# Gated linear attention over token groups, then a routed mixture of experts

A Trainium2 kernel in raw Bass, and a series of changes to it. Each change is traced through the code, then its result is given.

The tokens are handled in 16 groups of 512, one `attention_block` per group, and a second phase runs the experts. Within a block the tensor engine interleaves the eight levels of two head pairs (`both(c, l)`) with projections and transposes called items, which alternate between the two `PJ` banks. The scalar engine takes most items out of PSUM, the vector engine masks, scales and accumulates states, and gpsimd computes the roots, query products and gate products. A block also finishes the preceding group's output (`output_product`, `add_residual`) and normalizes the coming group, whose values rotate through the two slots of `X1`. Hand-written semaphores with counted waits order the engines.

## The inputs

The reference program's inputs, by name, type and shape:

~~~text
L0_attn_x: float32 [8, 1024, 128]
L0_attn_Wq: float32 [128, 512]
L0_attn_Wk: float32 [128, 512]
L0_attn_Wv: float32 [128, 512]
L0_attn_Wa: float32 [128, 512]
L0_attn_ba: float32 [512]
L0_attn_Wo: float32 [512, 128]
L0_attn_gamma: float32 [128]
L0_attn_beta: float32 [128]
L0_ffn_gate_w: float32 [8, 128]
L0_ffn_w_gate: float32 [8, 128, 176]
L0_ffn_w_up: float32 [8, 128, 176]
L0_ffn_w_down: float32 [8, 176, 128]
L0_ffn_sw_gate: float32 [128, 352]
L0_ffn_sw_up: float32 [128, 352]
L0_ffn_sw_down: float32 [352, 128]
~~~

## The kernel

This version passes the check below. Parts that the changes do not touch are left out, as marked.

~~~python
import concourse.bass as bass
from concourse import mybir
from contextlib import ExitStack
F32 = mybir.dt.float32
F32R = mybir.dt.float32r
U32 = mybir.dt.uint32
ALU = mybir.AluOpType
ACT = mybir.ActivationFunctionType
AX = mybir.AxisListType
B, SEQ, D = 8, 1024, 128
H, DH = 8, 64
P = 128
NT = 4
GT = NT * P
NG = B * SEQ // GT
NP_ = H // 2
SEQ_GROUPS = SEQ // GT
E, F, NS, TOPK, SCALE = 8, 176, 2, 2, 2.5
EF = E * F
FT = EF // P
SF = F * NS
FTILES = [(t, P) for t in range(FT)] + [(FT, P), (FT + 1, P), (FT + 2, SF - 2 * P)]
NF = len(FTILES)
LN_EPS, NORM_EPS = 1e-5, 1e-12
LEVELS = [0, 1, 2, 4, 8, 16, 32, 64]
BLOCKS = LEVELS.index(16)
BANK = {l: 1 - l % 2 for l in range(1, len(LEVELS))}
T_AT = {2: 0, 4: 256, 8: 384, 16: 448, 32: 480, 64: 496, 128: 504}
class AttentionSems:
    def __init__(self, sem):
        self.link = sem("link")
        self.var_ready = sem("var_ready")
        self.rstd_ready = sem("rstd_ready")
        self.wo_done = sem("wo_done")
        self.wo_read = sem("wo_read")
        self.proj_done = sem("proj_done")
        self.act_evac = sem("act_evac")
        self.sq_read = sem("sq_read")
        self.rn_ready = sem("rn_ready")
        self.v_scaled = sem("v_scaled")
        self.q_one = sem("q_one")
        self.t_ready = sem("t_ready")
        self.x1_ready = sem("x1_ready")
        self.xhat_ready = sem("xhat_ready")
        self.xt_done = sem("xt_done")
        self.xn_tmp = sem("xn_tmp")
        self.xh_ready = sem("xh_ready")
        self.xl_ready = sem("xl_ready")
        self.lv_done = sem("lv_done")
        self.merged = sem("merged")
        self.placed = sem("placed")
        self.q_up = sem("q_up")
        self.q_last = sem("q_last")
        self.k_up = sem("k_up")
        self.carried = sem("carried")
        self.kv_done = sem("kv_done")
        self.s_step = sem("s_step")
        self.within_done = sem("within_done")
        self.o_done = sem("o_done")
        self.ot_ready = sem("ot_ready")
        self.xh2_ready = sem("xh2_ready")
        self.xt2_ready = sem("xt2_ready")
        self.all = [self.link, self.var_ready, self.rstd_ready, self.wo_done, self.wo_read, self.proj_done, self.act_evac,
                    self.sq_read, self.rn_ready, self.v_scaled, self.q_one, self.t_ready, self.x1_ready, self.xhat_ready,
                    self.xt_done, self.xn_tmp, self.xh_ready, self.xl_ready, self.lv_done, self.merged, self.placed, self.q_up, self.q_last, self.k_up,
                    self.carried, self.kv_done, self.s_step, self.within_done, self.o_done, self.ot_ready,
                    self.xh2_ready, self.xt2_ready]
class MoeSems:
    def __init__(self, sem):
        self.link = sem("link")
        self.var_ready = sem("var_ready")
        self.rstd_ready = sem("rstd_ready")
        self.exp_in = sem("exp_in")
        self.exp_done = sem("exp_done")
        self.wh_ready = sem("wh_ready")
        self.routed = sem("routed")
        self.xhat_ready = sem("xhat_ready")
        self.xt_done = sem("xt_done")
        self.ct_done = sem("ct_done")
# ... lines 80 to 92 left out
    def __init__(self, engine, sem):
        self.engine, self.sem, self.n = engine, sem, 0
# ... lines 95 to 98 left out
class Norms:
    def __init__(self, nc, s, st, mv, ve, rs, half):
        self.nc, self.s, self.st, self.mv, self.ve, self.rs, self.half = nc, s, st, mv, ve, rs, half
    def statistics(self, link, lane, src):
        nc, s = self.nc, self.s
        for t in range(NT):
            last = nc.vector.bn_stats(self.st[:, lane, t, :], src(t))
        link(last)
        for t in range(NT):
            last = nc.vector.bn_aggr(self.mv[:, lane, t, :], self.st[:, lane, t, :])
        link(last)
        nc.vector.tensor_scalar(self.ve[:, lane, :], self.mv[:, lane, :, 1], LN_EPS, None, ALU.add).then_inc(s.var_ready, 1)
    def roots(self, pool, counted, lanes):
        pool.wait_ge(self.s.var_ready, counted)
        n, lanes = len(lanes) * NT, slice(lanes[0], lanes[-1] + 1)
        self.nc.gpsimd.tensor_tensor(self.rs[:, lanes, :].rearrange("p l t -> p (l t)"), self.ve[:, lanes, :].rearrange("p l t -> p (l t)"),
                                     self.half[:, 0:n], ALU.pow).then_inc(self.s.rstd_ready, 1)
    def apply(self, v, lane, n, src, dst):
        v.wait_ge(self.s.rstd_ready, n)
        for t in range(NT):
            last = self.nc.vector.tensor_scalar(dst(t), src(t), self.mv[:, lane, t, 0:1], self.rs[:, lane, t:t + 1], ALU.subtract, ALU.mult)
        return last
    def __call__(self, v, link, n, src, dst, lane=0):
        self.statistics(link, lane, src)
        return self.apply(v, lane, n, src, dst)
def build(nc, x, Wq, Wk, Wv, Wa, ba, Wo, gamma, beta, gate_w, w_gate, w_up, w_down, sw_gate, sw_up, sw_down,
# ... lines 125 to 128 left out
    with top:
        def sbuf(ctx, name, shape, dt=F32):
            return ctx.enter_context(nc.sbuf_tensor(name, shape, dt))
        def sem(name):
            return top.enter_context(nc.semaphore(name))
        def clear(engine, used):
            for s in used.all:
                engine.sem_clear(s)
        X = sbuf(top, "X", [P, NG * NT, D])
        LG = sbuf(top, "LG", [P, NG * NT, E])
        ident = sbuf(top, "ident", [P, P])
        ST = sbuf(top, "ST", [P, 2, NT, 6])
        MV = sbuf(top, "MV", [P, 2, NT, 2])
        VE = sbuf(top, "VE", [P, 2, NT])
        RS = sbuf(top, "RS", [P, 2, NT])
        HALF = sbuf(top, "HALF", [P, NT * H])
        XHAT = sbuf(top, "XHAT", [P, NT, D])
        XH2 = sbuf(top, "XH2", [P, NT, D])
        OSUM = sbuf(top, "OSUM", [P, NT, D])
        XTMP = sbuf(top, "XTMP", [P, GT])
        XH = sbuf(top, "XH", [P, 2, GT], F32R)
        XL = sbuf(top, "XL", [P, 2, GT], F32R)
        load_first, load_rest, load_ffn, stored = sem("load_first"), sem("load_rest"), sem("load_ffn"), sem("stored")
        load_w, load_c = sem("load_w"), sem("load_c")
        def norms(s):
            return Norms(nc, s, ST, MV, VE, RS, HALF)
        def split3(out, wh, wl, xh, xl):
            nc.tensor.matmul(out, wl, xh, start=True, stop=False)
            nc.tensor.matmul(out, wh, xl, start=False, stop=False)
            return nc.tensor.matmul(out, wh, xh, start=False, stop=True)
        att = ExitStack()
        with att:
            WH = sbuf(att, "WH", [P, 4, H * DH], F32R)
            WL = sbuf(att, "WL", [P, 4, H * DH], F32R)
            WO = sbuf(att, "WO", [P, NP_, D])
            GW = sbuf(att, "GW", [P, E])
            BA = sbuf(att, "BA", [P, NP_])
            GB = sbuf(att, "GB", [P, 2])
            MASK = sbuf(att, "MASK", [P, 4, P], U32)
            X1 = sbuf(att, "X1", [P, 2, NT, D])
            X1N = sbuf(att, "X1N", [P, NT, D])
            Q0 = sbuf(att, "Q0", [P, 2, 2, GT])
            Q = sbuf(att, "Q", [P, NP_, 2, GT])
            K = sbuf(att, "K", [P, NP_, GT])
            KSQ = sbuf(att, "KSQ", [P, 2, GT])
            N2 = sbuf(att, "N2", [P, NT, H])
            RN = sbuf(att, "RN", [P, NT, H])
            AL = sbuf(att, "AL", [P, NP_, GT])
            TT = sbuf(att, "TT", [P, NP_, GT])
            V = sbuf(att, "V", [P, NT, H * DH])
            AT = sbuf(att, "AT", [P, 2, NT * 2, P])
            OT = sbuf(att, "OT", [P, NP_, GT])
            KTOK = sbuf(att, "KTOK", [P, 2, NT, P])
            S = sbuf(att, "S", [P, NP_, NT + 1, P])
            XT2 = sbuf(att, "XT2", [P, GT])
            RAW = Q[:, :, 0, :]
            L = [att.enter_context(nc.psum_tensor(f"L{i}", [P, 2 * NT * P], F32)) for i in range(2)]
            PJ = [att.enter_context(nc.psum_tensor(f"PJ{i}", [P, GT], F32)) for i in range(2)]
            OB = [att.enter_context(nc.psum_tensor(f"OB{i}", [P, GT], F32)) for i in range(2)]
            def take_input(act, s, got, slot):
                nc.scalar.activation(XTMP[:, :], got, ACT.Identity, scale=GB[:, 0:1], bias=GB[:, 1:2]).then_inc(s.xn_tmp, 1)
                act.wait_ge(s.xn_tmp, 1)
                nc.scalar.activation(XH[:, slot, :], XTMP[:, :], ACT.Copy).then_inc(s.xh_ready, 1)
            def input_remainder(pool, s, slot):
                pool.wait_ge(s.xh_ready, 1)
                nc.gpsimd.tensor_tensor(XL[:, slot, :], XTMP[:, :], XH[:, slot, :].bitcast(F32), ALU.subtract).then_inc(s.xl_ready, 1)
            def group_tile(g, t):
                if isinstance(g, int):
                    return X[:, g * NT + t, :]
                return X[:, bass.ds(g * NT + t, 1), :].rearrange("p o d -> p (o d)")
            def group_of(tensor, g):
                return tensor[:, bass.ds(g * NT, NT), :] if not isinstance(g, int) else tensor[:, g * NT:(g + 1) * NT, :]
            A = [AttentionSems(lambda name: sem(f"a{i}_{name}")) for i in range(2)]
            with nc.Block() as block:
# ... lines 203 to 219 left out
                def _(pool):
                    nc.gpsimd.memset(HALF[:, :], -0.5).then_inc(s.q_one, 1)
                    nc.gpsimd.memset(Q0[:, :, :, :], 0.0)
                    pool.wait_ge(s.q_one, 1)
                    norm = norms(s)
                    norm.roots(pool, 1, [0])
# ... lines 226 to 230 left out
                def _(act):
                    act.wait_ge(load_w, 4 * 16)
                    nc.scalar.activation(WH[:, :, :], RAW, ACT.Copy).then_inc(s.act_evac, 1)
                    act.wait_ge(s.xt_done, 1)
                    take_input(act, s, OB[1][:, :], 0)
                @block.tensor
                def _(pe):
                    pe.wait_ge(load_c, 7 * 16)
                    pe.wait_ge(s.xhat_ready, 1)
                    for t in range(NT):
                        last = nc.tensor.transpose(OB[1][:, t * P:(t + 1) * P], XHAT[:, t, :], ident[:, :])
                    last.then_inc(s.xt_done, 1)
                @block.vector
                def _(v):
# ... lines 245 to 247 left out
                    link(norm(v, link, 1, lambda t: group_tile(0, t), x1))
                    norm(v, link, 2, x1, lambda t: XHAT[:, t, :]).then_inc(s.xhat_ready, 1)
            FIRST = [[], [("k", 2), ("q", 2)], [("a", 2)], [("k", 3)], [("q", 3)], [("a", 3)], [("v", 0)], [("v", 1), ("v", 2), ("v", 3)]]
            BETWEEN = [("r", 0), ("r", 1), ("t", 0)]
            SECOND = [[("x", 0)], [("l", 0)], [("k", 4)], [("q", 4)], [("a", 4)], [("k", 5)], [("q", 5)], [("a", 5)]]
            END = [("n", t) for t in range(NT)] + [("r", 2), ("r", 3)]
            NEXT = [it for its in SECOND for it in its if it[0] in "kqa"] + END[:NT]
            NL = len(LEVELS)
            def attention_block(g, hf, start=False, first=False, final=False):
# ... lines 257 to 268 left out
                with nc.Block() as block:
                    @block.sync
                    def _(sp):
                        clear(sp, other)
                    @block.tensor
                    def _(pe):
                        def item(kind, n):
                            if (kind, n) not in at_item:
                                return
                            i = at_item[kind, n]
                            bank = PJ[i % 2]
                            if i >= 2:
                                pe.wait_ge(taken_sem(i - 2), taken[i - 2])
                            x = 1 - hf if kind == "n" or kind in "kqa" and n >= NP_ else hf
                            if x != hf and not start:
                                pe.wait_ge(s.xl_ready, 1)
                            if kind in "kqa":
                                w, p = "qkva".index(kind), n % NP_
                                cols = slice(p * P, (p + 1) * P)
                                last = split3(bank[:, :], WH[:, w, cols], WL[:, w, cols], XH[:, x, :], XL[:, x, :])
                            elif kind in "nv":
                                w, toks = "qkva".index("k" if kind == "n" else "v"), slice(n * P, (n + 1) * P)
                                last = split3(bank[:, :], XH[:, x, toks], XL[:, x, toks], WH[:, w, :], WL[:, w, :])
                            elif kind in "xt":
                                ready, src = (s.xh2_ready, XH2) if kind == "x" else (s.xhat_ready, XHAT)
                                pe.wait_ge(ready, 1)
                                for t in range(NT):
                                    last = nc.tensor.transpose(bank[:, t * P:(t + 1) * P], src[:, t, :], ident[:, :])
                            elif kind == "l":
                                pe.wait_ge(s.act_evac, evac("x", 0))
                                for t in range(NT):
                                    last = nc.tensor.matmul(bank[:, t * E:(t + 1) * E], XT2[:, t * P:(t + 1) * P], GW[:, :],
                                                            start=True, stop=True)
                            else:
                                pe.wait_ge(s.k_up, up(n // 2, NL - 1, n % 2))
                                for t in range(NT):
                                    last = nc.tensor.transpose(bank[:, t * P:(t + 1) * P], K[:, n, t * P:(t + 1) * P], ident[:, :])
                            last.then_inc(s.proj_done, 1)
                        def level(c, l, i):
# ... lines 308 to 312 left out
                            elif l == 1:
                                if c:
                                    pe.wait_ge(s.q_one, i + 1)
                                pe.wait_ge(s.merged, mg(c, 0, i))
                            else:
# ... lines 318 to 340 left out
                        def both(c, l):
                            level(c, l, 0)
                            level(c, l, 1)
                        def within_tiles(c, i):
                            p = 2 * c + i
                            pe.wait_ge(s.merged, mg(c, BLOCKS - 1, i))
                            pe.wait_ge(s.placed, pl(c, NL - 1, i))
                            pe.wait_ge(s.v_scaled, NT)
                            if c:
                                pe.wait_ge(s.ot_ready, i + 1)
                            elif i == 0 and not first:
                                pe.wait_ge(s.wo_read, 1)
                            for t in range(NT):
                                for h in range(2):
                                    last = nc.tensor.matmul(OB[i][h * DH:(h + 1) * DH, t * P:(t + 1) * P],
                                                            V[:, t, (2 * p + h) * DH:(2 * p + h + 1) * DH],
                                                            AT[:, i, 2 * t + h, :], start=(t == 0),
                                                            stop=(hf == 0 and t == 0), skip_group_check=True)
                            last.then_inc(s.within_done, 1)
                        def key_values(c, i):
                            p = 2 * c + i
                            pe.wait_ge(s.act_evac, evac("r", p))
                            for t in range(NT):
                                last = nc.tensor.matmul(L[i][:, t * P:(t + 1) * P], KTOK[:, i, t, :],
                                                        V[:, t, p * P:(p + 1) * P], start=True, stop=True)
                            last.then_inc(s.kv_done, 1)
# ... lines 367 to 375 left out
                                    last = nc.tensor.matmul(OB[i][h * DH:(h + 1) * DH, t * P:(t + 1) * P],
                                                            S[:, p, t, h * DH:(h + 1) * DH], Q[:, p, h, t * P:(t + 1) * P],
                                                            start=False, stop=True, skip_group_check=True)
                            last.then_inc(s.o_done, 1)
                        if start:
                            for it in items:
                                item(*it)
                            return
                        for l in range(NL):
                            both(0, l)
                            for it in FIRST[l]:
                                item(*it)
                            if l == 0 and not first:
                                output_product(s)
                        for it in BETWEEN[:2]:
                            item(*it)
                        for i in range(2):
                            within_tiles(0, i)
                        for i in range(2):
                            key_values(0, i)
                        item(*BETWEEN[2])
                        for l in range(NL):
                            both(1, l)
                            for it in SECOND[l]:
                                item(*it)
                            if l < 2:
                                from_states(0, l)
                        for t in range(NT):
                            item("n", t)
                        for i in range(2):
                            within_tiles(1, i)
                            item("r", 2 + i)
                        for i in range(2):
                            key_values(1, i)
# ... lines 410 to 412 left out
                    def _(act):
                        def item(kind, n):
                            if kind == "v" or (kind, n) not in at_item:
                                return
                            i = at_item[kind, n]
                            act.wait_ge(s.proj_done, i + 1)
                            bank = PJ[i % 2]
                            if kind == "k":
                                last = nc.scalar.activation(K[:, n % NP_, :], bank[:, :], ACT.Copy)
                            elif kind == "n":
                                if n >= 2:
                                    act.wait_ge(s.sq_read, n - 1)
                                last = nc.scalar.activation(KSQ[:, n % 2, :], bank[:, :], ACT.Square)
                            elif kind == "q":
                                if not start:
                                    act.wait_ge(s.lv_done, lv(n // 2 - 1, 0, n % 2))
                                    if n >= NP_:
                                        act.wait_ge(s.q_one, n - NP_ + 1)
                                for h in range(2):
                                    rows = slice(h * DH, (h + 1) * DH)
                                    last = nc.scalar.activation(Q0[rows, n % 2, h, :], bank[rows, :], ACT.Copy)
                            elif kind == "a":
                                p = n % NP_
                                last = nc.scalar.activation(AL[:, p, :], bank[:, :], ACT.Sigmoid, bias=BA[:, p:p + 1])
                            elif kind == "t":
                                take_input(act, s, bank[:, :], 1 - hf)
                                act.sem_inc(s.act_evac, 1)
                                return
                            elif kind == "x":
                                last = nc.scalar.activation(XT2[:, :], bank[:, :], ACT.Copy)
                            elif kind == "l":
                                last = nc.scalar.activation(group_of(LG, g - 1), bank[:, 0:NT * E].rearrange("p (t e) -> p t e", e=E), ACT.Copy)
                            else:
                                last = nc.scalar.activation(KTOK[:, n % 2, :, :].rearrange("p t k -> p (t k)"), bank[:, :], ACT.Copy)
                            last.then_inc(s.act_evac, 1)
                        def place(c, l):
                            sz = LEVELS[l]
                            for i in range(2):
                                act.wait_ge(s.lv_done, lv(c, l, i))
                                act.wait_ge(s.merged, mg(c, BLOCKS - 1, i))
                                for b in range(0, P, 2 * sz):
                                    at = BANK[l] * GT
                                    last = nc.scalar.activation(AT[b:b + sz, i, :, b + sz:b + 2 * sz],
                                                                L[i][b:b + sz, at:at + 2 * NT * sz].rearrange("p (n i) -> p n i", i=sz), ACT.Copy)
                                last.then_inc(s.placed, 1)
                        def take_outputs(c, i):
                            act.wait_ge(s.o_done, 2 * c + i + 1)
                            nc.scalar.activation(OT[:, 2 * c + i, :], OB[i][:, :], ACT.Copy).then_inc(s.ot_ready, 1)
                        def last_update(c, i):
                            p = 2 * c + i
                            act.wait_ge(s.lv_done, lv(c, NL - 1, i))
                            for t in range(NT):
                                q = Q[:, p, :, t * P + DH:(t + 1) * P]
                                last = nc.scalar.activation(q, q, ACT.Copy, scale=run_products(p, DH)[:, t, 0:1])
                            last.then_inc(s.q_last, 1)
                        if start:
                            for it in items:
                                item(*it)
                            return
                        for l in range(NL):
                            if l == 2 and not final:
                                act.wait_ge(s.x1_ready, 1)
                                if not first:
                                    act.wait_ge(s.wo_read, 1)
                                nc.scalar.activation(X1[:, 1 - hf, :, :], X1N[:, :, :], ACT.Copy)
                            if l >= BLOCKS:
                                place(0, l)
                            for it in FIRST[l]:
                                item(*it)
                        for it in BETWEEN[:2]:
                            item(*it)
                        for i in range(2):
                            last_update(0, i)
                        item(*BETWEEN[2])
                        for l in range(NL):
                            if l >= BLOCKS:
                                place(1, l)
                            for it in SECOND[l]:
                                item(*it)
                            if l < 2:
                                take_outputs(0, l)
                        for it in END[:NT]:
                            item(*it)
                        for i in range(2):
                            last_update(1, i)
                            item("r", 2 + i)
                        for i in range(2):
                            take_outputs(1, i)
                    @block.gpsimd
                    def _(pool):
                        def first_runs(p):
                            pool.wait_ge(s.act_evac, evac("a", p))
                            if p >= NP_ and not start:
                                pool.wait_ge(s.o_done, p - NP_ + 1)
                            nc.gpsimd.tensor_tensor(Q[:, p % NP_, :, :], Q0[:, p % 2, :, :],
                                                    AL[:, p % NP_, :].unsqueeze(1).broadcast_to([P, 2, GT]), ALU.mult).then_inc(s.q_one, 1)
                        def gate_products(c):
                            pair = slice(2 * c % NP_, 2 * c % NP_ + 2)
# ... lines 511 to 513 left out
                            for n, sz in enumerate((2, 4, 8, 16, 32, 64, 128)):
                                src = AL[:, pair, :] if sz == 2 else TT[:, pair, T_AT[sz // 2]:T_AT[sz // 2] + 2 * GT // sz]
                                src = src.rearrange("p n (m two) -> p n m two", two=2)
                                if n:
                                    pool.wait_ge(s.t_ready, before + n)
                                nc.gpsimd.tensor_tensor(TT[:, pair, T_AT[sz]:T_AT[sz] + GT // sz], src[:, :, :, 0],
                                                        src[:, :, :, 1], ALU.mult).then_inc(s.t_ready, 1)
                        def update(c, l, i):
                            p, sz = 2 * c + i, LEVELS[l]
                            pool.wait_ge(s.lv_done, lv(c, l, i))
                            if c and sz > 1:
                                pool.wait_ge(s.t_ready, l - 1)
                            q = Q[:, p, :, :].rearrange("p h (m two s) -> p h m two s", two=2, s=sz)[:, :, :, 1, :]
                            t = run_products(p, sz)[:, :, 0].unsqueeze(1).unsqueeze(3).broadcast_to([P, 2, GT // sz // 2, sz])
                            nc.gpsimd.tensor_tensor(q, q, t, ALU.mult).then_inc(s.q_up, 1)
                        def key_norms(t):
                            nc.gpsimd.tensor_tensor(RN[:, t, :], N2[:, t, :], HALF[:, 0:H], ALU.pow).then_inc(s.rn_ready, 1)
                        def prepare_next():
                            for p in (NP_, NP_ + 1):
# ... lines 533 to 563 left out
                    def _(v):
                        link, norm = Link(v, s.link), norms(s)
                        def squared_norms():
                            for t in range(NT):
                                v.wait_ge(s.act_evac, evac("n", t))
                                nc.vector.tensor_reduce(N2[:, t, :], KSQ[:, t % 2, :].rearrange("p (h d) -> p h d", d=DH), AX.X, ALU.add).then_inc(s.sq_read, 1)
                            v.wait_ge(s.sq_read, NT)
                            nc.vector.tensor_scalar(N2[:, :, :], N2[:, :, :], NORM_EPS ** 2, None, ALU.max)
                        def scale_values():
                            for t in range(NT):
                                v.wait_ge(s.rn_ready, t + 1)
                                i = at_item["v", t]
                                v.wait_ge(s.proj_done, i + 1)
                                nc.vector.tensor_tensor(V[:, t, :].rearrange("p (h d) -> p h d", d=DH),
                                                        PJ[i % 2][:, :].rearrange("p (h d) -> p h d", d=DH),
                                                        RN[:, t, :].unsqueeze(2).broadcast_to([P, H, DH]), ALU.mult).then_inc(s.v_scaled, 1)
                        x2, xh2 = lambda t: group_tile(g - 1, t), lambda t: XH2[:, t, :]
                        attended = lambda t: OSUM[:, t, :]
                        coming, x1 = lambda t: group_tile(g + 1, t), lambda t: X1N[:, t, :]
                        second = 1 if final else 2
                        def beside(l):
                            if not final:
                                if l == 0:
                                    norm.apply(v, 1, 1, coming, x1).then_inc(s.x1_ready, 1)
                                    v.wait_ge(s.x1_ready, 1)
                                    norm.statistics(link, 1, x1)
                                elif l == 6:
                                    norm.apply(v, 1, second, x1, lambda t: XHAT[:, t, :]).then_inc(s.xhat_ready, 1)
                            if not first:
                                if l == 0:
                                    add_residual(v, s, hf)
                                    norm.statistics(link, 0, attended)
                                elif l == 4:
                                    link(norm.apply(v, 0, second, attended, attended))
                                elif l == 5:
                                    link(nc.vector.tensor_tensor(group_of(X, g - 1), group_of(X, g - 1), OSUM[:, :, :], ALU.add))
                                    norm.statistics(link, 0, x2)
                        def levels(c):
                            for l, sz in enumerate(LEVELS):
                                for i in range(2):
                                    p = 2 * c + i
                                    v.wait_ge(s.lv_done, lv(c, l, i))
                                    if l:
                                        if c and sz > 1:
                                            v.wait_ge(s.t_ready, l - 1)
                                        k = K[:, p, :].rearrange("p (m two s) -> p m two s", two=2, s=sz)[:, :, 0, :]
                                        t = run_products(p, sz)[:, :, 1].unsqueeze(2).broadcast_to([P, GT // sz // 2, sz])
                                        nc.vector.tensor_tensor(k, k, t, ALU.mult).then_inc(s.k_up, 1)
                                    if l == 0:
                                        if c:
                                            v.wait_ge(s.within_done, i + 1)
                                        nc.vector.tensor_tensor(AT[:, i, :, :], L[i][:, :].rearrange("p (n i) -> p n i", i=P),
                                                                ident[:, :].unsqueeze(1).broadcast_to([P, 2 * NT, P]), ALU.mult).then_inc(s.merged, 1)
                                    elif l < BLOCKS:
                                        m = P // sz // 2
                                        seconds = lambda ap: ap.rearrange("p n (m two s) -> p n m two s", two=2, s=sz)[:, :, :, 1, :]
                                        got = L[i][:, BANK[l] * GT:(BANK[l] + 1) * GT].rearrange("p (n m s) -> p n m s", m=m, s=sz)
                                        mask = seconds(MASK[:, l - 1, :].unsqueeze(1)).broadcast_to([P, 2 * NT, m, sz])
                                        v.wait_ge(s.merged, mg(c, l - 1, i))
                                        nc.vector.copy_predicated(seconds(AT[:, i, :, :]), mask, got).then_inc(s.merged, 1)
                                if c == 0:
                                    beside(l)
                        def states(c):
                            for i in range(2):
                                p = 2 * c + i
                                v.wait_ge(s.kv_done, p + 1)
                                for t in range(NT):
                                    kv = L[i][:, t * P:(t + 1) * P]
                                    if t:
                                        v.wait_ge(s.s_step, p * NT + t)
                                    if t == 0 and hf == 0:
                                        ins = nc.vector.tensor_copy(S[:, p, 1, :], kv)
                                    else:
                                        ins = nc.vector.scalar_tensor_tensor(S[:, p, t + 1, :], S[:, p, t, :],
                                                                             TT[:, p, T_AT[128] + t:T_AT[128] + t + 1], kv, ALU.mult, ALU.add)
                                    ins.then_inc(s.s_step, 1)
                        if start:
                            squared_norms()
                            return
                        if hf:
                            nc.vector.tensor_copy(S[:, :, 0, :], S[:, :, NT, :]).then_inc(s.carried, 1)
                            v.wait_ge(s.carried, 1)
                        if first:
                            v.wait_ge(load_rest, 16)
                        if not final:
                            norm.statistics(link, 1, coming)
                        levels(0)
                        scale_values()
                        if not first:
                            norm.apply(v, 0, second + 1, x2, xh2).then_inc(s.xh2_ready, 1)
                        states(0)
                        levels(1)
                        if not final:
                            squared_norms()
                        states(1)
            def run_products(p, sz):
                src = AL[:, p, :] if sz == 1 else TT[:, p, T_AT[sz]:T_AT[sz] + GT // sz]
                return src.rearrange("p (m two) -> p m two", two=2)
            def output_product(s):
                for t in range(NT):
                    for p in range(NP_):
                        last = nc.tensor.matmul(OB[0][:, t * P:(t + 1) * P], OT[:, p, t * P:(t + 1) * P], WO[:, p, :],
                                                start=(p == 0), stop=(p == NP_ - 1))
                last.then_inc(s.wo_done, 1)
            def add_residual(v, s, hf):
                v.wait_ge(s.wo_done, 1)
                nc.vector.tensor_tensor(OSUM[:, :, :], OB[0][:, :].rearrange("p (t d) -> p t d", d=D), X1[:, 1 - hf, :, :], ALU.add).then_inc(s.wo_read, 1)
                v.wait_ge(s.wo_read, 1)
            def output_norm(v, link, norm, s, g):
                link(norm(v, link, 1, lambda t: OSUM[:, t, :], lambda t: OSUM[:, t, :]))
                x2 = group_of(X, g - 1)
                link(nc.vector.tensor_tensor(x2, x2, OSUM[:, :, :], ALU.add))
                norm(v, link, 2, lambda t: group_tile(g - 1, t), lambda t: XH2[:, t, :]).then_inc(s.xh2_ready, 1)
            attention_block(-1, 1, start=True)
            attention_block(0, 0, first=True)
# ... lines 679 to 682 left out
            with nc.Block() as block:
                s = A[0]
                @block.tensor
                def _(pe):
                    output_product(s)
                    pe.wait_ge(s.xh2_ready, 1)
                    for t in range(NT):
                        last = nc.tensor.transpose(PJ[0][:, t * P:(t + 1) * P], XH2[:, t, :], ident[:, :])
# ... lines 691 to 696 left out
                def _(v):
                    add_residual(v, s, 0)
                    output_norm(v, Link(v, s.link), norms(s), s, NG)
# ... lines 700 to 705 left out
                def _(act):
                    act.wait_ge(s.xt_done, 1)
                    nc.scalar.activation(XT2[:, :], PJ[0][:, :], ACT.Copy).then_inc(s.xt2_ready, 1)
                    act.wait_ge(s.proj_done, 1)
                    nc.scalar.activation(group_of(LG, NG - 1), PJ[1][:, 0:NT * E].rearrange("p (t e) -> p t e", e=E), ACT.Copy)
        moe = ExitStack()
        with moe:
            COLS = EF + SF
            GUH = sbuf(moe, "GUH", [P, 2, COLS], F32R)
            GUL = sbuf(moe, "GUL", [P, 2, COLS], F32R)
            GUR = sbuf(moe, "GUR", [P, 2, COLS])
            WD = sbuf(moe, "WD", [P, NF, D])
            CHL = sbuf(moe, "CHL", [P, NG * NT, 2 * E])
            CH = sbuf(moe, "CH", [P, NG * NT, E], F32R)
            W8 = [sbuf(moe, f"W8_{i}", [P, NG * NT, E]) for i in range(4)]
            R1 = [sbuf(moe, f"R1_{i}", [P, NG * NT, 1]) for i in range(4)]
            RANK = sbuf(moe, "RANK", [P, E])
            SELR = sbuf(moe, "SELR", [2 * E, FT, P])
            SEL = sbuf(moe, "SEL", [2 * E, FT, P], F32R)
            CT = sbuf(moe, "CT", [2 * E, 2, GT], F32R)
            SG = sbuf(moe, "SG", [P, 2, GT])
            TU = sbuf(moe, "TU", [P, 2, GT])
            HG = sbuf(moe, "HG", [P, 2, GT])
            G = [moe.enter_context(nc.psum_tensor(f"G{i}", [P, GT], F32)) for i in range(2)]
            U = [moe.enter_context(nc.psum_tensor(f"U{i}", [P, GT], F32)) for i in range(2)]
            C = [moe.enter_context(nc.psum_tensor(f"C{i}", [P, GT], F32)) for i in range(2)]
            Y = [moe.enter_context(nc.psum_tensor(f"Y{i}", [P, GT], F32)) for i in range(2)]
            M = [MoeSems(lambda name: sem(f"m{i}_{name}")) for i in range(2)]
            def norm_next(v, link, norm, s, g, n):
                norm(v, link, n, lambda t: tile_of(g, t), lambda t: XHAT[:, t, :]).then_inc(s.xhat_ready, 1)
            def tile_of(g, t):
                if isinstance(g, int):
                    return X[:, g * NT + t, :]
                return X[:, bass.ds(g * NT + t, 1), :].rearrange("p o d -> p (o d)")
            def transpose_next(pe, s, g, slot):
                pe.wait_ge(s.xhat_ready, 1)
                for t in range(NT):
                    last = nc.tensor.transpose(C[0][:, t * P:(t + 1) * P], XHAT[:, t, :], ident[:, :])
# ... lines 744 to 748 left out
            CHT = sbuf(moe, "CHT", [P, NT, 2 * E])
            def take_next_dve(v, s, slot):
                v.wait_ge(s.xt_done, 1)
                nc.vector.tensor_copy(XTMP[:, :], C[0][:, :]).then_inc(s.xtmp, 1)
            def take_next_act(act, s, slot):
                act.wait_ge(s.ct_done, 1)
                nc.scalar.activation(CT[:, slot, :], C[1][0:2 * E, :], ACT.Copy).then_inc(s.xh_ready, 1)
                act.wait_ge(s.xtmp, 1)
                nc.scalar.activation(XH[:, slot, :], XTMP[:, :], ACT.Copy).then_inc(s.xh_ready, 1)
            def take_next_pool(pool, s, slot):
                pool.wait_ge(s.xh_ready, 2)
                nc.gpsimd.tensor_tensor(XL[:, slot, :], XTMP[:, :], XH[:, slot, :].bitcast(F32), ALU.subtract)
            with nc.Block() as block:
# ... lines 762 to 813 left out
                def _(act):
# ... lines 815 to 818 left out
                    for i in range(2):
                        nc.scalar.activation(GUH[:, i, :], GUR[:, i, :], ACT.Copy).then_inc(s.wh_ready, 1)
                    take_next_act(act, s, 0)
                @block.gpsimd
# ... lines 823 to 829 left out
                def _(pe):
                    pe.wait_ge(s.routed, 1)
                    transpose_next(pe, s, 0, 0)
            def add_output(v, link, norm, s, g, hf):
                src = lambda t: Y[1 - hf][:, t * P:(t + 1) * P]
                link(norm(v, link, 1, src, lambda t: OSUM[:, t, :]))
                x2 = X[:, bass.ds((g - 1) * NT, NT), :] if not isinstance(g, int) else X[:, (g - 1) * NT:g * NT, :]
                nc.vector.tensor_tensor(x2, x2, OSUM[:, :, :], ALU.add).then_inc(s.x_final, 1)
            def store(sp, s, g):
                sp.wait_ge(s.x_final, 1)
                if isinstance(g, int):
                    sp.dma_start(y_g[:, g - 1, :, :], X[:, (g - 1) * NT:g * NT, :]).then_inc(stored, 16)
                else:
                    sp.dma_start(y_g[:, bass.ds(g - 1, 1), :, :].rearrange("p o t d -> p (o t) d"),
                                 X[:, bass.ds((g - 1) * NT, NT), :]).then_inc(stored, 16)
            def moe_block(g, hf, first=False, final=False):
                s, other = M[1 - hf], M[hf]
                with nc.Block() as block:
# ... lines 848 to 853 left out
                    def _(pe):
                        def hidden(f):
                            col, rows = f * P, FTILES[f][1]
                            cols = slice(col, col + rows)
                            if f >= 2:
                                pe.wait_ge(s.silu_done, f - 1)
                            split3(G[f % 2][0:rows, :], GUH[:, 0, cols], GUL[:, 0, cols], XH[:, hf, :], XL[:, hf, :]).then_inc(s.g_done, 1)
                            if f >= 2:
                                pe.wait_ge(s.tu_done, f - 1)
# ... lines 863 to 935 left out
                def _(v):
                    add_output(v, Link(v, s.link), norms(s), s, NG, 0)
                @block.gpsimd
                def _(pool):
                    norms(s).roots(pool, 1, [0])
# ... lines 941 to 944 left out
_INS = ["L0_attn_x", "L0_attn_Wq", "L0_attn_Wk", "L0_attn_Wv", "L0_attn_Wa", "L0_attn_ba", "L0_attn_Wo", "L0_attn_gamma",
# ... lines 946 to 960 left out
def kernel(**inputs):
# ... lines 962 to 968 left out
    for name, a in {**given, **{f"const_{n}": a for n, a in constants().items()}}.items():
        arrays[name] = a
        args.append(nc.dram_tensor(name, a.shape, _mybir.dt.from_np(a.dtype), kind="ExternalInput").ap())
    out = nc.dram_tensor("out_0", (B, SEQ, D), F32, kind="ExternalOutput").ap()
# ... lines 973 to 976 left out
~~~

## The check

Each version is built for the chip and then run in the instruction-level simulator with its race detector on. The run must end, and the outputs must be finite and agree with the reference within bounds. A version can fail by a data race (a PSUM bank conflict among them), a semaphore race, a deadlock, NaN or inf, wrong values, a read of memory that it has not written, or a refusal by the build. The simulator fills memory that was never written with NaN and refuses most reads of bytes that still belong to an earlier tile.

## Change 1, to the kernel above

~~~diff
--- before.py
+++ after.py
@@ -594,10 +594,15 @@
                                     add_residual(v, s, hf)
                                     norm.statistics(link, 0, attended)
                                 elif l == 4:
-                                    link(norm.apply(v, 0, second, attended, attended))
+                                    link(norm.apply(v, 0, 1, attended, attended))
+                                    link(nc.vector.tensor_tensor(group_of(X, g - 1), group_of(X, g - 1), OSUM[:, :, :], ALU.add))
                                 elif l == 5:
-                                    link(nc.vector.tensor_tensor(group_of(X, g - 1), group_of(X, g - 1), OSUM[:, :, :], ALU.add))
                                     norm.statistics(link, 0, x2)
+                            if not final:
+                                if l == 5:
+                                    link(norm.apply(v, 1, 1, coming, x1))
+                                elif l == 6:
+                                    norm.statistics(link, 1, x1)
                         def levels(c):
                             for l, sz in enumerate(LEVELS):
                                 for i in range(2):
@@ -650,7 +655,9 @@
                         levels(0)
                         scale_values()
                         if not first:
-                            norm.apply(v, 0, second + 1, x2, xh2).then_inc(s.xh2_ready, 1)
+                            norm.apply(v, 0, 2, x2, xh2).then_inc(s.xh2_ready, 1)
+                        if not final:
+                            norm.apply(v, 1, 2, x1, lambda t: XHAT[:, t, :]).then_inc(s.xhat_ready, 1)
                         states(0)
                         levels(1)
                         if not final:
~~~

In `beside`, the update of `X` moves to level 4, lane 1 calls of `norm.apply` and `norm.statistics` are added, `rstd_ready` counts change, and an `XHAT` write follows `scale_values`. Two things are to be checked: whether each new `rstd_ready` count covers the root its `norm.apply` reads, and whether `MV` and `RS` lane 1 hold the statistics of the tensor being normalized at each use.

The level 4 call now waits for `rstd_ready` >= 1. In a block that is not final, the lane 1 call in `beside(0)` passed that wait before `norm.statistics(link, 0, attended)` was issued, so this count by itself does not cover lane 0's root. This branch needs `not first`, so group 0's block skips it. Count 2 before the new `XHAT` write is the count level 6 already waited for.

`MV` lane 1 holds the statistics of `x1` from level 0. The level 5 call normalizes `coming` with them, a wrong value that the comparison of outputs would show.

`XHAT` is now written twice in each block that is not final. Level 6 raises `xhat_ready` to 1, and the call after `scale_values` raises it to 2. The item `("t", 0)` executes `pe.wait_ge(ready, 1)`, which level 6 satisfies. Ahead of it, `within_tiles(0, i)` waits for `v_scaled` >= 4, raised by the last instruction of `scale_values`, before the new write; `key_values` waits for `act_evac`. Nothing holds the transposes back until the second write is done. They race with it on `XHAT`, already in group 0's block.

Verdict: it fails with a data race.

Result: the version failed with a data race.

~~~text
RaceCondition: Single-core race (core 0)
READ(XHAT) without proper synchronization with prior op WRITE(XHAT) which is DVE instruction #99, but this READ is only synchronized with DVE instructions through #98.
Prior Instruction I-1188 : DVE TensorScalarPtr wait:S[a0_rstd_ready]>=2 out=[dt.float32@XHAT_set:[[512, 128], [1, 128]]] in=[dt.float32@X1N_set:[[512, 128], [1, 128]], dt.float32@MV_set+8:[[16, 128], [1, 1]], dt.float32@RS_set+4:[[8, 128], [1, 1]]] op0=AluOpType.subtract reverse0=False op1=AluOpType.mult reverse1=False apply_transpose=False is_tensor_scalar_addr=False is_scalar_tensor_tensor=False is_tensor_tensor_scan=False negate_second_output=False 
[cut]
~~~

## Change 2, to the kernel above

~~~diff
--- before.py
+++ after.py
@@ -40,7 +40,6 @@
         self.v_scaled = sem("v_scaled")
         self.q_one = sem("q_one")
         self.t_ready = sem("t_ready")
-        self.x1_ready = sem("x1_ready")
         self.xhat_ready = sem("xhat_ready")
         self.xt_done = sem("xt_done")
         self.xn_tmp = sem("xn_tmp")
@@ -61,7 +60,7 @@
         self.xh2_ready = sem("xh2_ready")
         self.xt2_ready = sem("xt2_ready")
         self.all = [self.link, self.var_ready, self.rstd_ready, self.wo_done, self.wo_read, self.proj_done, self.act_evac,
-                    self.sq_read, self.rn_ready, self.v_scaled, self.q_one, self.t_ready, self.x1_ready, self.xhat_ready,
+                    self.sq_read, self.rn_ready, self.v_scaled, self.q_one, self.t_ready, self.xhat_ready,
                     self.xt_done, self.xn_tmp, self.xh_ready, self.xl_ready, self.lv_done, self.merged, self.placed, self.q_up, self.q_last, self.k_up,
                     self.carried, self.kv_done, self.s_step, self.within_done, self.o_done, self.ot_ready,
                     self.xh2_ready, self.xt2_ready]
@@ -166,7 +165,6 @@
             GB = sbuf(att, "GB", [P, 2])
             MASK = sbuf(att, "MASK", [P, 4, P], U32)
             X1 = sbuf(att, "X1", [P, 2, NT, D])
-            X1N = sbuf(att, "X1N", [P, NT, D])
             Q0 = sbuf(att, "Q0", [P, 2, 2, GT])
             Q = sbuf(att, "Q", [P, NP_, 2, GT])
             K = sbuf(att, "K", [P, NP_, GT])
@@ -470,11 +468,6 @@
                                 item(*it)
                             return
                         for l in range(NL):
-                            if l == 2 and not final:
-                                act.wait_ge(s.x1_ready, 1)
-                                if not first:
-                                    act.wait_ge(s.wo_read, 1)
-                                nc.scalar.activation(X1[:, 1 - hf, :, :], X1N[:, :, :], ACT.Copy)
                             if l >= BLOCKS:
                                 place(0, l)
                             for it in FIRST[l]:
@@ -579,13 +572,12 @@
                                                         RN[:, t, :].unsqueeze(2).broadcast_to([P, H, DH]), ALU.mult).then_inc(s.v_scaled, 1)
                         x2, xh2 = lambda t: group_tile(g - 1, t), lambda t: XH2[:, t, :]
                         attended = lambda t: OSUM[:, t, :]
-                        coming, x1 = lambda t: group_tile(g + 1, t), lambda t: X1N[:, t, :]
+                        coming, x1 = lambda t: group_tile(g + 1, t), lambda t: X1[:, 1 - hf, t, :]
                         second = 1 if final else 2
                         def beside(l):
                             if not final:
                                 if l == 0:
-                                    norm.apply(v, 1, 1, coming, x1).then_inc(s.x1_ready, 1)
-                                    v.wait_ge(s.x1_ready, 1)
+                                    link(norm.apply(v, 1, 1, coming, x1))
                                     norm.statistics(link, 1, x1)
                                 elif l == 6:
                                     norm.apply(v, 1, second, x1, lambda t: XHAT[:, t, :]).then_inc(s.xhat_ready, 1)
~~~

`X1N`, `x1_ready` and the scalar engine's copy are removed, so that the vector engine normalizes the coming group straight into `X1[:, 1 - hf]`, ordered by `link`. Two things are to be checked: whether `link` orders the write of `X1[:, 1 - hf]` before `norm.statistics` reads it, and whether `add_residual` reads the preceding group's values from `X1[:, 1 - hf]` before they are overwritten.

`norm.apply` returns the last of its four `tensor_scalar`, and `link(norm.apply(v, 1, 1, coming, x1))` receives it. `statistics` itself uses the same `link(last)` between the `bn_stats` that write `ST` and the `bn_aggr` that read it. The write of `X1[:, 1 - hf]` is ordered the same way before the `bn_stats` that read it, and writer and reader are both on the vector engine. The first place holds.

In `beside(0)` the `if not final` part comes first and holds this write. The `if not first` part follows and calls `add_residual`, which waits for `wo_done` and adds `OB[0]` and `X1[:, 1 - hf, :, :]` into `OSUM`. `OB[0]` holds the output product of group g - 1, since `OSUM` is later added to `group_of(X, g - 1)`. The slot, however, has just received group g + 1.

In every block that is neither first nor final, the residual therefore comes from a group two places further on. All waits are met and all numbers stay finite, so the kernel ends with wrong values.

Verdict: it gives wrong values.

Result: the version gave wrong values.

~~~text
output 0 (8, 1024, 128): relative error 3.957e-01 (under 2e-2 is asked for); farthest at (0, 763, 103): 2.383274555206299 for -3.0892248153686523
~~~

## Change 3, to the kernel above

~~~diff
--- before.py
+++ after.py
@@ -479,11 +479,10 @@
                                 place(0, l)
                             for it in FIRST[l]:
                                 item(*it)
-                        for it in BETWEEN[:2]:
+                        for it in BETWEEN:
                             item(*it)
                         for i in range(2):
                             last_update(0, i)
-                        item(*BETWEEN[2])
                         for l in range(NL):
                             if l >= BLOCKS:
                                 place(1, l)
~~~

On the scalar engine, the item `("t", 0)`, which calls `take_input`, now runs before both calls of `last_update(0, i)` instead of after them. Two things are to be checked: whether the tensor engine can reach the transposes of `("t", 0)` and raise `proj_done` without a `q_last` from `last_update(0, i)`, and whether `from_states(0, i)` still reads `Q` only after that update.

The tensor engine reaches `("t", 0)` after `("r", 0)`, `("r", 1)`, `within_tiles(0, i)` and `key_values(0, i)`. `within_tiles(0, i)` waits for `merged`, `placed` and `v_scaled`, and for `wo_read` when the block is not first. `placed` comes from `place(0, l)` in the scalar engine's level loop, and the others from the vector engine. `key_values(0, i)` waits for `act_evac` of the two `r` items, which the scalar engine still takes ahead of `("t", 0)`. The item itself waits for a `PJ` bank and for `xhat_ready`, raised at level 6. None of these is `q_last`, so `proj_done` arrives and the scalar engine goes on.

`last_update(0, 0)` and `last_update(0, 1)` still run in that order and ahead of the level loop, so `q_last` reaches 1 and then 2 with the same meaning. Each waits only for `lv_done` of level 7, raised before the tensor engine's `BETWEEN` items. `from_states(0, l)` is unchanged and follows `("t", 0)` on the tensor engine, so the moved item waits for nothing behind it. The order of items is the same, which keeps every `act_evac` count.

Verdict: it passes the check.

Result: the version passed the check.

## Change 4, on top of change 3

~~~diff
--- before.py
+++ after.py
@@ -385,15 +385,14 @@
                             both(0, l)
                             for it in FIRST[l]:
                                 item(*it)
-                            if l == 0 and not first:
+                            if l == 1 and not first:
                                 output_product(s)
-                        for it in BETWEEN[:2]:
+                        for it in BETWEEN:
                             item(*it)
                         for i in range(2):
                             within_tiles(0, i)
                         for i in range(2):
                             key_values(0, i)
-                        item(*BETWEEN[2])
                         for l in range(NL):
                             both(1, l)
                             for it in SECOND[l]:
@@ -479,10 +478,11 @@
                                 place(0, l)
                             for it in FIRST[l]:
                                 item(*it)
-                        for it in BETWEEN:
+                        for it in BETWEEN[:2]:
                             item(*it)
                         for i in range(2):
                             last_update(0, i)
+                        item(*BETWEEN[2])
                         for l in range(NL):
                             if l >= BLOCKS:
                                 place(1, l)
~~~

The tensor engine issues `output_product` after level 1 and `("t", 0)` before `within_tiles(0, i)`, while the scalar engine again takes `("t", 0)` after `last_update(0, i)`. Two things are to be checked: whether `both(0, 1)` and `FIRST[1]` need nothing that the vector engine issues behind `add_residual`'s wait on `wo_done`, and whether `xhat_ready` and the `PJ` bank for `("t", 0)` come without `within_tiles(0, i)` or `key_values(0, i)`.

In `levels(0)` the vector engine raises `merged` for both `i` at level 0, and only then enters `beside(0)`, where `add_residual` waits for `wo_done`. For `c == 0` the printed wait of level 1 is `merged` with `mg(c, 0, i)`, already raised. `FIRST[1]` holds `("k", 2)` and `("q", 2)`; with `n` below `NP_`, `x` equals `hf` and `xl_ready` is not awaited. `FIRST[0]` is empty, so they are items 0 and 1, and the bank wait under `i >= 2` does not apply. The tensor engine reaches `output_product` and releases the vector engine. `within_tiles(0, 0)` still waits for `wo_read` before reusing `OB[0]`.

`xhat_ready` is raised in `beside(6)`, inside `levels(0)`, from levels the tensor engine has already issued. The bank of `("t", 0)` is that of `("r", 0)`, two items earlier. The scalar engine frees it with a copy into `KTOK` that waits only for `proj_done`. It then runs `last_update(0, i)`, which waits for level 7's `lv_done`, and takes `("t", 0)`. The blocks that moved behind are not items, so every `proj_done` count stays.

Verdict: it passes the check.

Result: the version passed the check.
